# A change to a kernel

A Trainium2 kernel in raw Bass. Each change is traced through the code before it is run; then its result is given, and at the end why.

## The inputs

The reference program's inputs, by name, type and shape:

~~~text
x: float32 [6250, 256]
src: int32 [200000]
dst: int32 [200000]
edge_attr_3: float32 [200000, 3]
L0_gnn_W: float32 [256, 256]
L0_gnn_a_src: float32 [8, 32]
L0_gnn_a_dst: float32 [8, 32]
L0_gnn_edge_W: float32 [256, 3]
L0_gnn_edge_b: float32 [256]
L0_gnn_bias: float32 [256]
L0_ffn_Wr: float32 [256, 8]
L0_ffn_br: float32 [8]
L0_ffn_W1: float32 [8, 256, 512]
L0_ffn_b1: float32 [8, 512]
L0_ffn_W2: float32 [8, 512, 256]
L0_ffn_b2: float32 [8, 256]
L0_ffn_gamma: float32 [256]
L0_ffn_beta: float32 [256]
~~~

## The kernel

This version passes the check below. Parts that the changes do not touch are left out, as marked.

~~~python
from contextlib import ExitStack
import concourse.bass as bass
from concourse import mybir
F32, BF16, I32, U32 = mybir.dt.float32, mybir.dt.bfloat16, mybir.dt.int32, mybir.dt.uint32
ALU, ACT, AX = mybir.AluOpType, mybir.ActivationFunctionType, mybir.AxisListType
P = 128
N, E = 6250, 200000
D, H, HD = 256, 8, 32
EF = 3
FF, NX, TOPK = 512, 8, 2
LN_EPS = 1e-5
CAPACITY = float(-(-N * 5 // (4 * NX)))
# ... lines 13 to 18 left out
W = 4
SLOTS = P * W
Q = 16 // W
PAIRS = W // 2
EPP = -(-E // P)
PADS = P * EPP - E
ROWS_MAX = N + E // W + -(-PADS // W)
BLOCKS = -(-ROWS_MAX // P) // Q * Q + (Q if (-(-ROWS_MAX // P)) % Q else 0)
STEPS = BLOCKS // Q
GROUPS = -(-BLOCKS // P)
UNIT = 256
HALVES = SLOTS // UNIT
SUBS = 3
SUB = EPP // SUBS
assert SUB * SUBS == EPP and SLOTS == HALVES * UNIT and W == 2 * PAIRS
ROW = D + H
# ... lines 35 to 38 left out
KA = 3 * EF
KE = 3 * (KA + 1)
ITEMS = 2 * BLOCKS
ITILES = -(-ITEMS // P)
FIRSTS = NT * P
OUTSCR = FIRSTS + BLOCKS
NODE_ROWS = -(-(OUTSCR + ITEMS) // P) * P
# ... lines 46 to 50 left out
def merge_moments(nc, dve, stats, halves, moments, made, rows=(0, NT), before=0):
    r = slice(*rows)
    m0, v0, m1, v1 = (stats[:, r, i] for i in (1, 2, 4, 5))
    nc.vector.tensor_tensor(halves[:, 0, r], m0, m1, ALU.add).then_inc(made, 1)
    nc.vector.tensor_tensor(halves[:, 1, r], m0, m1, ALU.subtract).then_inc(made, 1)
# ... lines 56 to 61 left out
def spread(ap, n):
    return ap.unsqueeze(ap.ndim).broadcast_to([*ap.shape, n])
# ... lines 64 to 67 left out
    def sb(self, name, shape, dt=F32):
        return self.enter_context(self.nc.sbuf_tensor(name, shape, dt))
# ... lines 70 to 73 left out
def prologue(nc, a, scr, keep):
    with Scope(nc) as m:
        x_all = keep["x1"]
        dst_i = m.sb("dst_i", [P, EPP + 1], I32)
        src_i = m.sb("src_i", [P, EPP], I32)
        attr = m.sb("attr", [P, EPP * EF])
        work = m.sb("work", [P, 4, EPP])
# ... lines 81 to 86 left out
        unit_at = m.sb("unit_at", [P, GROUPS, HALVES])
        unit_half = m.sb("unit_half", [P, GROUPS * HALVES])
        reached = m.sb("reached", [P, GROUPS * HALVES])
        sub_f = m.sb("sub_f", [P, GROUPS * HALVES])
        sub_i = m.sb("sub_i", [P, GROUPS * HALVES], I32)
        signs = m.sb("signs", [P, GROUPS * HALVES])
        sign_out = m.sb("sign_out", [P, SUB])
        run_f = m.sb("run_f", [P, GROUPS * HALVES])
        run_i = m.sb("run_i", [P, GROUPS * HALVES], I32)
        slot_at = m.sb("slot_at", [P, HALVES, UNIT])
        row_at = m.sb("row_at", [P, GROUPS])
        base = m.sb("base", [P, GROUPS])
        base_mod = m.sb("base_mod", [P, GROUPS])
        tiny = m.sb("tiny", [P, 4])
        ro = m.sb("ro", [P, P, W + 1])
        flags = m.sb("flags", [P, P])
        parts = m.sb("parts", [P, KA, SLOTS], BF16)
        item = m.sb("item", [P, GROUPS, 2])
        item_to = m.sb("item_to", [P, GROUPS, 2])
        item_i = m.sb("item_i", [P, GROUPS, 2], I32)
# ... lines 107 to 113 stand in the diff
        stats = m.sb("stats", [P, NT, 6])
        moments = m.sb("moments", [P, NT, 2])
        halves = m.sb("halves", [P, 4, NT])
        std = m.sb("std", [P, NT])
        rstd = m.sb("rstd", [P, NT, 1])
        shift = m.sb("shift", [P, NT, 1])
        eps = m.sb("eps", [P, 1])
        xn = m.sb("xn", [P, 2, D])
        xnT = m.sb("xnT", [P, 2, 2, P])
        w_nat = m.sb("w_nat", [P, 2, D])
        w_ext = m.sb("w_ext", [P, 2, TABROW])
        a_diag = m.sb("a_diag", [P, 2, 2, H])
        a_col = m.sb("a_col", [P, 2, 2])
        out_rows = m.sb("out_rows", [P, NODE_RING, TABROW])
        enc_f = m.sb("enc_f", [KA + 1, D])
# ... lines 129 to 131 left out
        p_h = [m.ps(f"p_h{i}", [P, TABROW]) for i in range(2)]
        p_w = m.ps("p_w", [P, 512])
        p_small = m.ps("p_small", [P, 512])
        p_mask = m.ps("p_mask", [P, HALVES, UNIT], I32)
        p_v, p_last, p_carry = p_small[:, 0:4 * H], p_small[0:1, 64:64 + P], p_small[:, 256:257]
        p_corner = p_w[:, 0:SUBS * P].rearrange("p (s q) -> p s q", s=SUBS)
        npos, t1, t2, slot = (work[:, i, :] for i in range(4))
        compared = work[:, 1, :].bitcast(BF16)[:, 0:GROUPS * HALVES * SUBS * P]
        here = [work[:, 0, i * SLOTS:(i + 1) * SLOTS].rearrange("p (u s) -> p u s", u=HALVES) for i in range(2)]
        valid = work[:, 1, 0:SLOTS]
        ids = work[:, 1, SLOTS:2 * SLOTS].bitcast(I32)
        away = work[:, 1, 2 * SLOTS:3 * SLOTS]
        left = work[:, 2, 0:EF * SLOTS].rearrange("p (f s) -> p f s", f=EF)
        subs = attr[:, 0:GROUPS * HALVES * SUB].rearrange("p (c e) -> p c e", c=GROUPS * HALVES)
        words = rec[:, :, :].rearrange("p e w -> p (e w)")
# ... lines 147 to 153 stand in the diff
            last_down attr_copied rec_filled rec_stored slots_stored rec_pad_made corner_made cornered subs_at counted diag_made wT_made v_made wext_made stats_made moments_made
            std_made rstd_made shift_made xn_made xT_made xT_moved h_made rows_made enc_split run_at
            spread_out attr_hi attr_left attr_mid attr_made rows_out table_stored items_made items_stored items_loaded ends_made ends_stored
            dummy_made dummy_stored base_made""".split()
        s = {n: m.sem("s_" + n) for n in names}
        s.update({n: keep["pool_dma"][n] for n in ("enc_loaded", "enc_moved")})
        s_subs = keep["pool_dma"]["subs"]
        s_runs = [keep["pool_dma"][f"runs{i}"] for i in range(2)]
        s_stored = [m.sem(f"s_node_stored{i}") for i in range(NODE_RING)]
        s_x = [m.sem(f"s_x_loaded{i}") for i in range(X_PIECES)]
        keep["spent"] += [*(s[n] for n in names), *s_stored, *s_x]
        piece = (TILES - 1) // X_PIECES
        assert piece * X_PIECES == TILES - 1 and piece % 4 == 0
        block = m.enter_context(nc.Block())
        def node_loop(engine, first, step, last_step):
# ... lines 169 to 180 left out
        def _(sp):
# ... lines 182 to 187 left out
            sp.dma_start(src_i[0:whole, :], a["src"][0:whole * EPP].rearrange("(p e) -> p e", e=EPP)).then_inc(s["src_loaded"], 16)
            sp.dma_start(src_i[whole:P, 0:rest], a["src"][whole * EPP:E].rearrange("(p e) -> p e", p=1)).then_inc(s["src_loaded"], 16)
            flat = a["attr"].rearrange("e f -> (e f)")
            sp.dma_start(attr[0:whole, :], flat[0:whole * EPP * EF].rearrange("(p e) -> p e", p=whole)).then_inc(s["attr_loaded"], 16)
            sp.dma_start(attr[whole:P, 0:rest * EF], flat[whole * EPP * EF:E * EF].rearrange("(p e) -> p e", p=1)).then_inc(s["attr_loaded"], 16)
# ... lines 193 to 206 left out
            sp.dma_start(scr["rows"][DUMMY:DUMMY + 1, :], dummy[:, :]).then_inc(s["dummy_stored"], 16)
            def store(t, b, rows=slice(0, P)):
                sp.wait_ge(s["rows_made"], t + 1)
                to = block_of(scr["rows"].rearrange("(t p) n -> t p n", p=P), t)
                sp.dma_start(to[rows, :], out_rows[rows, b, :]).then_inc(s_stored[b], 16)
# ... lines 212 to 215 left out
            for g in range(GROUPS):
                n = min(P, BLOCKS - g * P)
# ... lines 218 to 222 left out
                sp.dma_start(scr["block_attr"].rearrange("c (b s) -> b c s", s=SLOTS)[b0:b0 + n, :, :], parts[0:n, :, :]).then_inc(s["table_stored"], 16)
            whole_groups = BLOCKS // P
# ... lines 225 to 229 left out
            sp.dma_start(keep["item_row"][:, 0:ITEMS], flat_items[0:ITEMS].partition_broadcast(P)).then_inc(s["items_loaded"], 16)
            for t in range(ITILES):
                n = min(P, ITEMS - t * P)
                sp.dma_start(keep["item_col"][0:n, t:t + 1], flat_items[t * P:t * P + n].rearrange("(p o) -> p o", o=1)).then_inc(s["items_loaded"], 16)
                sp.dma_start(keep["item_of"][0:n, t:t + 1], scr["item_of"].rearrange("b e -> (b e)")[t * P:t * P + n]
                             .rearrange("(p o) -> p o", o=1)).then_inc(s["items_loaded"], 16)
            sp.wait_ge(s["ends_made"], 1)
            sp.dma_start(scr["item_to"].rearrange("(o b) e -> o (b e)", o=1), end_i[:, :, :].rearrange("o b e -> o (b e)")).then_inc(s["ends_stored"], 16)
            sp.wait_ge(s["ends_stored"], 16)
            for t in range(ITILES):
                n = min(P, ITEMS - t * P)
                sp.dma_start(keep["item_to"][0:n, t:t + 1], scr["item_to"].rearrange("b e -> (b e)")[t * P:t * P + n]
                             .rearrange("(p o) -> p o", o=1)).then_inc(s["items_loaded"], 16)
            sp.wait_ge(s["items_loaded"], 16 * (1 + 3 * ITILES))
            sp.wait_ge(s["table_stored"], 48 * GROUPS)
            sp.wait_ge(s["dummy_stored"], 32)
        @block.gpsimd
        def _(pool):
            nc.gpsimd.iota(npos, pattern=[[-1, EPP]], base=0, channel_multiplier=-EPP,
                           allow_small_or_imprecise_dtypes=True).then_inc(s["consts_made"], 1)
            nc.gpsimd.memset(x_all[:, TILES - 1:NT, :], 0.0).then_inc(s["zeros_made"], 1)
            nc.gpsimd.memset(keep["ident"][:, :], 0.0).then_inc(s["ident_made"], 1)
            pool.wait_ge(s["ident_made"], 1)
            nc.gpsimd.affine_select(out=keep["ident"][:, :], in_=keep["ident"][:, :], compare_op=ALU.not_equal, fill=1.0, base=0,
                                    pattern=[[-1, P]], channel_multiplier=1).then_inc(s["ident_made"], 1)
            for g in range(GROUPS):
                ins = nc.gpsimd.iota(unit_at[:, g, :], pattern=[[UNIT, HALVES]], base=g * P * SLOTS, channel_multiplier=SLOTS,
                                     allow_small_or_imprecise_dtypes=True)
            ins.then_inc(s["consts_made"], 1)
            nc.gpsimd.memset(ones[:, :], 1.0).then_inc(s["consts_made"], 1)
            nc.gpsimd.memset(eps[:, :], LN_EPS).then_inc(s["consts_made"], 1)
            nc.gpsimd.iota(slot_at[:, :, :], pattern=[[UNIT, HALVES], [1, UNIT]], base=0, channel_multiplier=SLOTS,
                           allow_small_or_imprecise_dtypes=True).then_inc(s["consts_made"], 1)
            nc.gpsimd.iota(row_at[:, :], pattern=[[P * P, GROUPS]], base=0, channel_multiplier=P,
# ... lines 264 to 271 stand in the diff
                for f in range(EF):
                    pool.dma_start(enc_f[EF * i + f:EF * i + f + 1, :], a["edge_W"].rearrange("n f -> f n")[f:f + 1, :],
                                   allow_slow_non_contiguous=True).then_inc(s["enc_loaded"], 16)
            pool.dma_start(enc_f[KA:KA + 1, :], a["edge_b"].rearrange("(o n) -> o n", o=1)).then_inc(s["enc_loaded"], 16)
            pool.wait_ge(s["slots_stored"], 16)
            pool.wait_ge(s["subs_at"], 1)
            pool.wait_ge(s["attr_copied"], 1)
            for c in range(GROUPS * HALVES):
                pool.indirect_dma_start(subs[:, c, :], None, scr["slots"],
                                        bass.IndirectOffsetOnAxis(ap=sub_i[:, c:c + 1], axis=0)).then_inc(s_subs, 16)
            def gather_runs(g):
                for u in range(HALVES):
                    pool.indirect_dma_start(runs[:, g % 2, u, :, :].rearrange("p s w -> p (s w)"), None, scr["records"],
                                            bass.IndirectOffsetOnAxis(ap=run_i[:, g * HALVES + u:g * HALVES + u + 1], axis=0)
                                            ).then_inc(s_runs[g % 2], 16)
            pool.wait_ge(s["enc_split"], 4)
            for j in range(3):
                pool.dma_start(keep["expander"][KA * j:KA * (j + 1), :], enc_p[0:KA, j, :]).then_inc(s["enc_moved"], 16)
                pool.dma_start(keep["expander"][3 * KA + j:3 * KA + j + 1, :], enc_p[KA:KA + 1, j, :]).then_inc(s["enc_moved"], 16)
            pool.wait_ge(s["run_at"], 1)
            pool.wait_ge(s["rec_stored"], 32)
            gather_runs(0)
            gather_runs(1)
            for g in range(GROUPS):
                pool.wait_ge(s["spread_out"], g + 1)
                if g:
                    pool.wait_ge(s["table_stored"], 48 * g)
                of = runs[:, g % 2, :, :, 2:2 + EF].rearrange("p u s f -> p f (u s)")
                nc.gpsimd.tensor_copy(parts[:, 0:EF, :], of).then_inc(s["attr_hi"], 1)
                pool.wait_ge(s["attr_left"], g + 1)
                nc.gpsimd.tensor_copy(parts[:, EF:2 * EF, :], left).then_inc(s["attr_mid"], 1)
                if g + 2 < GROUPS:
# ... lines 304 to 309 stand in the diff
            pe.wait_ge(s["ident_made"], 2)
            for i in range(2):
                for o in range(2):
                    last = nc.tensor.transpose(p_w[:, (2 * i + o) * P:(2 * i + o + 1) * P],
                                               w_nat[:, o, i * P:(i + 1) * P], keep["ident"][:, :])
            last.then_inc(s["wT_made"], 1)
            pe.wait_ge(s["diag_made"], 2)
            for i in range(2):
                for o in range(2):
                    last = nc.tensor.matmul(p_v[:, i * 2 * H:(i + 1) * 2 * H], w_nat[:, o, i * P:(i + 1) * P],
                                            a_diag[:, o, :, :].rearrange("p i h -> p (i h)"), start=(o == 0), stop=(o == 1))
            last.then_inc(s["v_made"], 1)
            for n, (col, made) in enumerate(((t1, FIRST_LAST_AT), (t1, ROW_LAST_AT))):
                pe.wait_ge(s["table"], made)
                nc.tensor.transpose(p_last, col[:, EPP - 1:EPP], keep["ident"][:, :]).then_inc(s["last_up"], 1)
                pe.wait_ge(s["table"], made + 1)
                nc.tensor.transpose(p_carry, carry_row[0:1, n, 0:P], keep["ident"][0:1, 0:1]).then_inc(s["last_down"], 1)
            pe.wait_ge(s["consts_made"], 3)
# ... lines 328 to 330 left out
            def transpose_tile(t, b):
# ... lines 332 to 334 left out
                for i in range(2):
                    last = nc.tensor.transpose(p_xT[b][:, i, :], xn[:, b, i * P:(i + 1) * P], keep["ident"][:, :])
                last.then_inc(s["xT_made"], 1)
            def project_tile(t, b):
# ... lines 339 to 341 left out
                for i in range(2):
                    last = nc.tensor.matmul(p_h[b][:, :], xnT[:, b, i, :], w_ext[:, i, :], start=(i == 0), stop=(i == 1))
                last.then_inc(s["h_made"], 1)
# ... lines 345 to 354 left out
        def _(act):
            act.dma_start(w_nat[:, :, :], a["W"].rearrange("(c p) n -> p c n", p=P)).then_inc(s["w_loaded"], 16)
            for half in range(2):
                for i, name in enumerate(("a_src", "a_dst")):
                    v = a[name].rearrange("h (d o) -> (h d) o", o=1)[half * P:(half + 1) * P, :]
                    act.dma_start(a_col[:, half, i:i + 1], v).then_inc(s["w_loaded"], 16)
            act.wait_ge(s["attr_loaded"], 32)
            nc.scalar.copy(rec[:, :, 2:2 + EF], attr[:, :].rearrange("p (e f) -> p e f", f=EF)).then_inc(s["attr_copied"], 1)
            act.wait_ge(s["dst_loaded"], 48)
            nc.scalar.copy(rec[:, :, 2 + EF], dst_i[:, 1:EPP + 1]).then_inc(s["rec_filled"], 1)
            act.wait_ge(s["table"], SLOT_AT)
            nc.scalar.copy(rec[:, :, 0], slot).then_inc(s["rec_filled"], 1)
            act.wait_ge(s["subs_at"], 1)
            act.wait_ge(s_subs, 16 * GROUPS * HALVES)
            for c in range(GROUPS * HALVES):
                if c:
                    act.wait_ge(s["counted"], c)
                ins = nc.scalar.activation(sign_out[:, :], subs[:, c, :], ACT.Sign, bias=unit_half[:, c:c + 1], scale=-1.0,
# ... lines 373 to 379 stand in the diff
                    act.wait_ge(s["xT_made"], t - 1)
                nc.scalar.activation(xn[:, b, :], at(x_all, t), ACT.Identity, bias=at(shift, t), scale=at(rstd, t)).then_inc(s["xn_made"], 1)
            def move_transposed(t, b):
                act.wait_ge(s["xT_made"], t + 1)
                if not early(t, 2):
                    act.wait_ge(s["h_made"], t - 1)
                nc.scalar.copy(xnT[:, b, :, :], p_xT[b][:, :, :]).then_inc(s["xT_moved"], 1)
            def make_rows(t, b, stored):
                act.wait_ge(s["h_made"], t + 1)
                if not early(t, NODE_RING):
                    act.wait_ge(s_stored[b], stored * 16)
                nc.scalar.copy(out_rows[:, b, :], p_h[b % 2][:, :]).then_inc(s["rows_made"], 1)
            def first():
                normalize(0, 0)
                normalize(1, 1)
# ... lines 395 to 409 left out
        def _(dve):
# ... lines 411 to 413 left out
            nc.vector.memset(src_i[low, EPP - PADS:EPP], DUMMY).then_inc(s["pads"], 1)
            nc.vector.memset(attr[low, (EPP - PADS) * EF:EPP * EF], 0.0).then_inc(s["pads"], 1)
# ... lines 416 to 425 left out
            for half in range(2):
                for q in range(P // HD):
                    last = nc.vector.tensor_copy(a_diag[q * HD:(q + 1) * HD, half, :, half * (P // HD) + q],
                                                 a_col[q * HD:(q + 1) * HD, half, :])
            last.then_inc(s["diag_made"], 1)
            count = [0]
            def link(ins):
                count[0] += 1
                ins.then_inc(s["table"], 1)
                dve.wait_ge(s["table"], count[0])
# ... lines 436 to 439 left out
            dve.wait_ge(s["consts_made"], 1)
            link(nc.vector.tensor_tensor(t2, dst_i[:, 1:EPP + 1], dst_i[:, 0:EPP], ALU.subtract))
# ... lines 442 to 448 left out
            link(nc.vector.scalar_tensor_tensor(t1, t1, carry[:, 0:1], npos, ALU.min, ALU.subtract))
            floor_of(slot, t1, W, (W - 1) / 2 / W)
            link(nc.vector.scalar_tensor_tensor(slot, slot, -float(W), t1, ALU.mult, ALU.add))
            link(nc.vector.scalar_tensor_tensor(t2, slot, 0.0, t2, ALU.is_equal, ALU.max))
# ... lines 453 to 455 left out
            link(nc.vector.tensor_tensor_scan(carry_row[:, 1, 1:P + 1], p_last, carry_row[:, 1, 0:1].broadcast_to([1, P]), 0.0, ALU.add, ALU.add))
            dve.wait_ge(s["last_down"], 2)
            link(nc.vector.tensor_scalar(prefix[:, :], p_carry, float(W), -float(W), ALU.mult, ALU.add))
            link(nc.vector.scalar_tensor_tensor(t1, t1, float(W), slot, ALU.mult, ALU.add))
            link(nc.vector.tensor_scalar(slot, t1, prefix[:, 0:1], None, ALU.add))
            assert count[0] == SLOT_AT
            for i in range(SUBS):
                nc.vector.tensor_scalar(corner[:, i, :], keep["ident"][:, :], slot[:, i * SUB:i * SUB + 1], None, ALU.mult).then_inc(s["corner_made"], 1)
            dve.wait_ge(s["src_loaded"], 32)
            packed = t1.bitcast(I32)
            link(nc.vector.tensor_scalar(packed, dst_i[:, 1:EPP + 1], P - 1, 13, ALU.bitwise_and, ALU.logical_shift_left))
            nc.vector.tensor_tensor(rec_i[:, :, 1], packed, src_i[:, :], ALU.add).then_inc(s["rec_filled"], 1)
            dve.wait_ge(s["wT_made"], 1)
            nc.vector.tensor_copy(w_ext[:, :, 0:D], p_w[:, :].rearrange("p (i n) -> p i n", i=2)).then_inc(s["wext_made"], 1)
            dve.wait_ge(s["v_made"], 1)
# ... lines 471 to 477 stand in the diff
            link(nc.vector.tensor_tensor(comp, p_w[:, 0:SUBS * P].unsqueeze(1).broadcast_to([P, units, SUBS * P]),
                                         spread(u_flat, SUBS * P), ALU.is_le))
            link(nc.vector.tensor_reduce(reached[:, :], comp, AX.X, ALU.add))
            link(nc.vector.tensor_scalar(sub_f[:, :], reached[:, :], -1.0, 0.0, ALU.add, ALU.max))
            nc.vector.tensor_copy(sub_i[:, :], sub_f[:, :]).then_inc(s["subs_at"], 1)
            link(nc.vector.tensor_scalar(run_f[:, :], sub_f[:, :], float(SUB), SUB / 2 - 1, ALU.mult, ALU.add))
            dve.wait_ge(s["enc_loaded"], 160)
            nc.vector.tensor_copy(enc_p[:, 0, :], enc_f[:, :]).then_inc(s["enc_split"], 1)
            dve.wait_ge(s["enc_split"], 1)
            nc.vector.tensor_tensor(enc_left[:, :], enc_f[:, :], enc_p[:, 0, :], ALU.subtract).then_inc(s["enc_split"], 1)
            dve.wait_ge(s["enc_split"], 2)
            nc.vector.tensor_copy(enc_p[:, 1, :], enc_left[:, :]).then_inc(s["enc_split"], 1)
            dve.wait_ge(s["enc_split"], 3)
            nc.vector.tensor_tensor(enc_p[:, 2, :], enc_left[:, :], enc_p[:, 1, :], ALU.subtract).then_inc(s["enc_split"], 1)
            def measure(t):
# ... lines 493 to 500 left out
            dve.wait_ge(s["counted"], units)
# ... lines 502 to 510 left out
            def expand(g):
                far = float(g * P * SLOTS)
                run = runs[:, g % 2, :, :, :]
                dve.wait_ge(s_runs[g % 2], 16 * HALVES * (g // 2 + 1))
                b, row = base[:, g:g + 1], tiny[:, 0:1]
                floor_of(row, run[:, 0, 0, 0:1], W, (W - 1) / 2 / W)
                link(nc.vector.tensor_tensor(tiny[:, 1:2], run[:, 0, 0, REC - 1:REC], row, ALU.subtract))
# ... lines 518 to 523 left out
                while way:
                    to = here[n % 2]
                    link(nc.vector.scalar_tensor_tensor(p_mask[:, :, :], held, far + way, slot_at[:, :, :], ALU.subtract, ALU.is_ge))
# ... lines 527 to 529 left out
                    link(nc.vector.copy_predicated(run[:, :, way:, 1:REC - 1][:, :, ::-1, :],
                                                   spread(moved, REC - 2)[:, :, ::-1, :],
# ... lines 532 to 537 left out
                link(nc.vector.scalar_tensor_tensor(valid, flat_held, far, slot_at[:, :, :].rearrange("p u s -> p (u s)"),
                                                    ALU.subtract, ALU.is_equal))
                code = run.bitcast(I32)[:, :, :, 1].rearrange("p u s -> p (u s)")
# ... lines 541 to 543 left out
                link(nc.vector.scalar_tensor_tensor(away, ids, float(DUMMY), valid, ALU.subtract, ALU.mult))
                link(nc.vector.tensor_scalar(ro[:, :, 0:W].bitcast(I32), away.rearrange("p (r k) -> p r k", k=W), float(DUMMY), None, ALU.add))
# ... lines 546 to 548 left out
                link(nc.vector.tensor_scalar(place, near, base_mod[:, g:g + 1], None, ALU.subtract))
# ... lines 550 to 560 left out
                nc.vector.tensor_tensor(left, of, parts[:, 0:EF, :], ALU.subtract).then_inc(s["attr_left"], 1)
                nc.vector.memset(tiny[:, 3:4], 0.0).then_inc(s["rows_out"], 1)
                dve.wait_ge(s["attr_mid"], g + 1)
                nc.vector.tensor_tensor(parts[:, 2 * EF:3 * EF, :], left, parts[:, EF:2 * EF, :], ALU.subtract).then_inc(s["attr_made"], 1)
            for g in range(GROUPS):
# ... lines 566 to 569 left out
            link(nc.vector.tensor_tensor(item_to[:, :, 1], item[:, :, 1], block_f[:, :], ALU.subtract))
            link(nc.vector.tensor_tensor(item_to[:, :, 1], item_to[:, :, 1], last_new[:, :], ALU.mult))
            link(nc.vector.tensor_tensor(item_to[:, :, 1], item_to[:, :, 1], block_f[:, :], ALU.add))
            nc.vector.tensor_copy(item_i[:, :, 1], item_to[:, :, 1]).then_inc(s["items_made"], 1)
            nc.vector.tensor_copy(item_i[:, :, 0], block_f[:, :]).then_inc(s["items_made"], 1)
            link(nc.vector.tensor_tensor(item[:, :, 1], item[:, :, 1], block_f[:, :], ALU.add))
            link(nc.vector.tensor_tensor(item[:, :, 1], item[:, :, 1], last_ok[:, :], ALU.mult))
            nc.vector.tensor_tensor(item[:, :, 1], item[:, :, 1], block_f[:, :], ALU.subtract).then_inc(s["items_made"], 1)
            dve.wait_ge(s["items_loaded"], 16 * (1 + 2 * ITILES))
            row = keep["item_row"]
            nc.vector.memset(row[:, ITEMS:], -BIG)
            pairs = row[:, 0:ITEMS].rearrange("p (b e) -> p b e", e=2)
            nc.vector.tensor_copy(keep["base_i"][0:1, :], pairs[0:1, :, 0])
            link(nc.vector.memset(keep["item_flags"][:, :], -BIG))
            link(nc.vector.tensor_tensor(keep["item_flags"][:, 1:ITEMS], row[0:H, 1:ITEMS], row[0:H, 0:ITEMS - 1], ALU.not_equal))
# ... lines 585 to 601 stand in the diff
class Step:
    def __init__(self, s):
        self.s = s
    def of(self, i, u):
        self.par = u
        self.turn = i
        return self
    def next(self):
        return Step(self.s + 1).of(self.turn + (1 if self.par else 0), 1 - self.par)
    def prev(self):
        return Step(self.s - 1).of(self.turn - (0 if self.par else 1), 1 - self.par)
    def since(self, n):
        return not isinstance(self.s, int) or self.s >= n
def straight(k):
    return Step(k).of(k // RING, k % RING)
def edge_loop(nc, a, scr, keep):
    with Scope(nc) as m:
        rec = m.sb("rec_in", [P, RING, Q, W + 1])
        rec_i = rec[:, :, :, :].bitcast(I32)
# ... lines 621 to 642 left out
        p_sum = [m.ps(f"p_sum{i}", [P, 512]) for i in range(2)]
# ... lines 644 to 656 left out
        def loop(engine, body, last):
# ... lines 658 to 663 left out
            last()
# ... lines 665 to 669 left out
        def _(sp):
            def load_rows(q):
# ... lines 672 to 676 left out
                rows = scr["block_rows"].rearrange("(n q) (r w) -> n r q w", q=Q, w=W + 1)
                v = rows[q.s, :, :, :] if isinstance(q.s, int) else rows[bass.ds(q.s, 1), :, :, :].rearrange("o r q w -> (o r) q w")
# ... lines 679 to 686 left out
            def load_flags(q):
                if q.since(RING):
                    sp.wait_ge(s["tops"], q.prev().s)
                rows = scr["block_flags"].rearrange("(n q) r -> n q r", q=Q)
                v = block_of(rows, q.s)
                for b in range(Q):
                    sp.dma_start(flags[H * b:H * (b + 1), q.par, 0:P], v[b:b + 1, :].broadcast_to([H, P])).then_inc(s_flags[q.par], 16)
            def load_windows(q):
                for b in range(Q):
# ... lines 696 to 698 left out
                    sp.dma_start(win[:, q.par, b, :], scr["rows"][bass.ds(node, P), :]).then_inc(s_win[q.par], 16)
# ... lines 700 to 713 left out
            def last():
# ... lines 715 to 723 left out
            loop(nc.sync, body, last)
        @block.gpsimd
        def _(pool):
            def gather(q):
                pool.wait_ge(s_rec[q.par], 16 * (q.turn + 1))
                nc.gpsimd.sem_inc(s["waited_by_pool"], 1)
                for b in range(Q):
# ... lines 731 to 733 left out
                    for k in range(W):
                        pool.indirect_dma_start(src[:, q.par, b, k, :], None, scr["rows"],
# ... lines 736 to 739 left out
        def _(pe):
            def front(q, b):
# ... lines 742 to 749 left out
                for half in range(PAIRS):
                    if PAIRS * b + half >= len(p_enc) or q.since(1):
                        pe.wait_ge(s["prod"], PAIRS * n + half + 1 - len(p_enc))
                    for j in range(2):
                        k = 2 * half + j
                        slots = attrT[:, q.par, b, :].rearrange("c (r k) -> c k r", k=W)[:, k, :]
                        last = nc.tensor.matmul(p_enc[(PAIRS * b + half) % len(p_enc)][:, j, :], slots, keep["expander"][:, :], start=True, stop=True)
                    last.then_inc(s["enc"], 1)
# ... lines 758 to 770 left out
            def add_up(q, b):
# ... lines 772 to 775 left out
                for k in range(W):
                    last = nc.tensor.matmul(p_sum[b % 2][:, 0:ROW], hot[:, q.par, b, :], weighted[:, b, k, :], start=(k == 0), stop=(k == W - 1))
                last.then_inc(s["summed"], 1)
# ... lines 779 to 795 left out
            def last():
# ... lines 797 to 801 left out
            loop(nc.tensor, body, last)
        @block.scalar
        def _(act):
# ... lines 805 to 839 left out
            def move_sums(q, b):
# ... lines 841 to 846 left out
                nc.scalar.copy(sums[:, q.par, b, :], p_sum[b % 2][:, 0:ROW]).then_inc(s["sums"], 1)
# ... lines 848 to 890 left out
            def last():
# ... lines 892 to 896 left out
                act.wait_ge(s["stored"], 16 * BLOCKS)
# ... lines 898 to 901 left out
            loop(nc.scalar, body, last)
        @block.vector
        def _(dve):
# ... lines 905 to 938 left out
            def fall(q):
# ... lines 940 to 942 left out
                nc.vector.tensor_tensor(below[:, :, :, :], score[:, :, :, :], row_of(p_back).unsqueeze(2).broadcast_to([P, Q, W, H]),
                                        ALU.subtract).then_inc(s["below"], 1)
            def weigh(q, b):
# ... lines 946 to 948 left out
                nc.vector.tensor_tensor(heads(weighted[:, b, :, 0:D]), heads(src[:, q.par, b, :, 0:D]),
                                        spread(weighted[:, b, :, D:ROW], HD), ALU.mult).then_inc(s["weighted"], 1)
# ... lines 951 to 972 left out
            def last():
                body(straight(STEPS - 2))
                body(straight(STEPS - 1), False)
            nc.vector.memset(attrT[:, :, :, :], 1.0).then_inc(s["ones_set"], 1)
            nc.vector.memset(flags[:, :, :], 0.0).then_inc(s["ones_set"], 1)
            dve.wait_ge(s["ones_set"], 2)
            for b in range(Q):
                front(straight(0), b)
            loop(nc.vector, body, last)
def merge_blocks(nc, scr, keep):
    with Scope(nc) as m:
        x = m.sb("item_tops", [H, STEPS, Q, 2])
        run = m.sb("item_run", [H, ITEMS])
        tops = m.sb("chain_tops", [H, ITEMS])
        scale = m.sb("item_scale", [H, ITEMS])
        scales = m.sb("item_scales", [P, ITILES, H])
# ... lines 989 to 994 stand in the diff
        names = "tops_in parts_in twice run tops fall scale turned scales made chained whole last_up over put".split()
        s = {n: m.sem("m_" + n) for n in names}
        flat = x[:, :, :, :].rearrange("h n q e -> h (n q e)")
        last_n = ITEMS - (ITILES - 1) * P
        rows = lambda t: P if t < ITILES - 1 else last_n
        block = m.enter_context(nc.Block())
        @block.sync
        def _(sp):
            for q in range(Q):
                sp.dma_start(x[:, :, q, :], keep["tops"][q * H:(q + 1) * H, :, :]).then_inc(s["tops_in"], 16)
        @block.gpsimd
        def _(pool):
            for t in range(ITILES):
                n = rows(t)
                pool.indirect_dma_start(parts[0:n, t, :], None, scr["nodes"],
                                        bass.IndirectOffsetOnAxis(ap=keep["item_of"][0:n, t:t + 1], axis=0)).then_inc(s["parts_in"], 16)
            for t in range(ITILES):
                n = rows(t)
                pool.wait_ge(s["whole"], t + 1)
                pool.indirect_dma_start(scr["nodes"], bass.IndirectOffsetOnAxis(ap=keep["item_to"][0:n, t:t + 1], axis=0),
                                        whole[0:n, t, :], None).then_inc(s["put"], 16)
# ... lines 1016 to 1021 stand in the diff
            dve.wait_ge(s["twice"], 1)
            fl = keep["item_flags"]
            nc.vector.tensor_tensor_scan(run[:, :], fl[:, 0:ITEMS], flat, -BIG, ALU.add, ALU.max).then_inc(s["run"], 1)
            dve.wait_ge(s["run"], 1)
# ... lines 1026 to 1031 stand in the diff
            dve.wait_ge(s["parts_in"], 16 * ITILES)
            for t in range(ITILES):
                n = rows(t)
                dve.wait_ge(s["scales"], t + 1)
                nc.vector.tensor_tensor(parts[0:n, t, 0:D].rearrange("p (h d) -> p h d", h=H), parts[0:n, t, 0:D].rearrange("p (h d) -> p h d", h=H),
                                        spread(scales[0:n, t, :], HD), ALU.mult)
                nc.vector.tensor_tensor(parts[0:n, t, D:ROW], parts[0:n, t, D:ROW], scales[0:n, t, :], ALU.mult).then_inc(s["made"], 1)
            for t in range(ITILES - 1):
                dve.wait_ge(s["last_up"], t + 1)
                nc.vector.tensor_copy(over[:, t, :], p_over[:, :]).then_inc(s["over"], 1)
        @block.scalar
        def _(act):
            act.wait_ge(s["fall"], 1)
            nc.scalar.activation(scale[:, :], run[:, :], ACT.Exp).then_inc(s["scale"], 1)
            for t in range(ITILES):
                act.wait_ge(s["chained"], t + 1)
                nc.scalar.copy(whole[0:rows(t), t, :], p_sum[t % 2][0:rows(t), :]).then_inc(s["whole"], 1)
        @block.tensor
        def _(pe):
            pe.wait_ge(s["scale"], 1)
            for t in range(ITILES):
                n = rows(t)
                nc.tensor.transpose(p_scales[0:n, t, :], scale[:, t * P:t * P + n], keep["ident"][0:H, 0:H]).then_inc(s["turned"], 1)
            for t in range(ITILES):
                n = rows(t)
# ... lines 1057 to 1066 stand in the diff
                    nc.tensor.matmul(p_over[:, :], keep["ident"][:, P - 1:P], whole[:, t, :], start=True, stop=True).then_inc(s["last_up"], 1)
EXP_AT = (3, 17, 24)
INDEX_AT = 22
def epilogue(nc, a, scr, keep, out):
    hidden = FF // P
    blocks = -(-N // (2 * P))
    last_cols = N - (blocks - 1) * 2 * P
    assert last_cols <= P and NT == 2 * blocks and TOPK == 2 and NT % 10 == 0 and (TILES - 1) % 8 == 0
    firsts = [(t0, t0 + 10) for t0 in range(0, NT, 10)]
    lasts = [(t0, t0 + 8 if t0 + 9 < TILES else TILES) for t0 in range(0, TILES - 1, 8)]
    with Scope(nc) as m:
        x1 = keep["x1"]
        acc = m.sb("acc", [P, NT, ROW])
        moe = acc[:, :, 0:D]
        x2T = m.sb("x2T", [P, 2, NT * P])
        fresh = m.sb("fresh", [P, 2, D])
# ... lines 1083 to 1105 left out
        r_ = {n: m.sb("r_" + n, [1, w], dt) for n, w, dt in (
            ("br", NX, F32), ("logits", NX, F32), ("top", 1, F32), ("d", NX, F32), ("e", NX, F32), ("sum", 1, F32),
            ("p", NX, F32), ("load", NX, F32), ("q", NX, F32), ("over", NX, F32), ("under", NX, F32),
# ... lines 1109 to 1121 left out
        def _(sp):
# ... lines 1123 to 1141 left out
            def store(t, rows=P):
                dst = out[t * P:t * P + rows, :] if isinstance(t, int) else out[bass.ds(t * P, P), :]
                sp.wait_ge(s["result"], t + 1)
                sp.dma_start(dst, at(x1, t)[0:rows, :]).then_inc(s["stored"], 16)
# ... lines 1146 to 1150 left out
        def _(pool):
            def add_bias(rows):
                t0, t1 = rows
# ... lines 1154 to 1162 left out
            for rows in firsts:
                add_bias(rows)
# ... lines 1165 to 1176 left out
        def _(pe):
            def turn(t, b):
# ... lines 1179 to 1181 left out
                for i in range(2):
                    last = nc.tensor.transpose(p_T[b][:, i, :], normed[:, b, i * P:(i + 1) * P], keep["ident"][:, :])
                last.then_inc(s["x2T"], 1)
# ... lines 1185 to 1192 left out
            for i in range(2):
                last = nc.tensor.matmul(p_r[0:1, 0:NX], mean[:, i:i + 1], wr[:, i, :], start=(i == 0), stop=(i == 1))
            last.then_inc(s["logits"], 1)
# ... lines 1196 to 1198 left out
            def up(j, cols=2 * P):
                for n in range(TOPK * hidden):
# ... lines 1201 to 1203 left out
                    for i in range(2):
                        x = x2T[:, i, j * 2 * P:j * 2 * P + cols] if isinstance(j, int) else x2T[:, i, bass.ds(j * 2 * P, cols)]
                        last = nc.tensor.matmul(p_up[n % 4][:, 0:cols], w1[:, k, i, f * P:(f + 1) * P], x, start=(i == 0), stop=(i == 1))
                    last.then_inc(s["up"], 1)
            def down(j, b, tiles=2):
                for u in range(tiles):
# ... lines 1210 to 1212 left out
                    for n in range(TOPK * hidden):
                        k, f = n // hidden, n % hidden
                        last = nc.tensor.matmul(p_y[u][:, :], act_h[:, b, n, u * P:(u + 1) * P], w2[:, k, f, :], start=(n == 0), stop=(n == TOPK * hidden - 1))
                    last.then_inc(s["down"], 1)
# ... lines 1217 to 1229 left out
        def _(act):
# ... lines 1231 to 1237 left out
            def deviations(rows, merged, groups, made):
                t0, t1 = rows
# ... lines 1240 to 1279 left out
        def _(dve):
# ... lines 1281 to 1287 left out
            def attend(t, b):
                nc.vector.tensor_tensor(heads(fresh[:, b, :]), heads(at(acc, t)[:, 0:D]),
                                        spread(at(inverse, t), HD), ALU.mult).then_inc(s["gnn"], 1)
# ... lines 1291 to 1297 left out
            def first_norm(t, b):
# ... lines 1299 to 1301 left out
                nc.vector.tensor_scalar(normed[:, b, :], at(x1, t), moments[:, bass.ds(t, 1), 0], at(rstd, t),
                                        ALU.subtract, ALU.mult).then_inc(s["x2"], 1)
# ... lines 1304 to 1338 left out
            def link(ins):
                count[0] += 1
                ins.then_inc(s["small"], 1)
                dve.wait_ge(s["small"], count[0])
            def softmax(to, of, w, n):
                link(nc.vector.tensor_reduce(r_["top"][:, :], of, AX.X, ALU.max))
                link(nc.vector.tensor_scalar(r_["d"][:, 0:w], of, r_["top"][:, 0:1], None, ALU.subtract))
# ... lines 1346 to 1355 left out
            link(nc.vector.tensor_scalar(r_["over"][:, :], r_["load"][:, :], CAPACITY, None, ALU.is_gt))
            link(nc.vector.tensor_scalar(r_["under"][:, :], r_["load"][:, :], CAPACITY, None, ALU.is_le))
            link(nc.vector.tensor_scalar(r_["q"][:, :], r_["q"][:, :], 1.0, None, ALU.min))
            link(nc.vector.tensor_tensor(r_["q"][:, :], r_["q"][:, :], r_["over"][:, :], ALU.mult))
# ... lines 1360 to 1381 left out
            def finish(tiles):
                for b, t in enumerate(tiles):
# ... lines 1384 to 1386 left out
                    nc.vector.tensor_scalar(normed[:, b, :], at(moe, t), mean_t, at(rstd, t), ALU.subtract, ALU.mult).then_inc(s["normed"], 1)
# ... lines 1388 to 1426 left out
_INS = {"x": "x", "src": "src", "dst": "dst", "attr": "edge_attr_3", "W": "L0_gnn_W", "a_src": "L0_gnn_a_src",
# ... lines 1428 to 1430 left out
def build(nc, a, out):
    def dram(name, shape, dt=F32):
        return nc.dram_tensor("t_" + name, shape, dt, kind="Internal").ap()
    scr = dict(rows=dram("node_rows", (NT * P, TABROW)), slots=dram("edge_slots", (P * SUBS, SUB)),
               records=dram("edge_records", (P * EPP + UNIT, REC)), block_rows=dram("block_rows", (BLOCKS, P * (W + 1))),
               block_flags=dram("block_flags", (BLOCKS, P)), block_attr=dram("block_attr", (KA, BLOCKS * SLOTS), BF16),
               items=dram("items", (GROUPS * P, 2)), item_of=dram("item_of", (GROUPS * P, 2), I32),
               item_to=dram("item_to", (BLOCKS, 2), I32), nodes=dram("node_sums", (NODE_ROWS, ROW)))
    with Scope(nc) as m:
        pool_dma = {n: m.sem("s_pool_" + n) for n in ("enc_loaded", "enc_moved", "subs", "runs0", "runs1")}
        whole = dict(spent=[], pool_dma=pool_dma, ident=m.sb("ident", [P, P]), x1=m.sb("x1", [P, NT, D]))
        edge_part(nc, a, scr, whole)
        epilogue(nc, a, scr, whole, out)
def edge_part(nc, a, scr, whole):
    with Scope(nc) as m:
        keep = dict(
            whole, node_at=m.sb("node_at", [P, P]), expander=m.sb("expander", [KE, D], BF16),
            base_i=m.sb("base_i", [1, BLOCKS], I32), tops=m.sb("block_tops", [Q * H, STEPS, 2]),
# ... lines 1449 to 1455 stand in the diff
        merge_blocks(nc, scr, keep)
def kernel(**inputs):
    import numpy as np
    import concourse.bacc as bacc
    from concourse.bass_utils import run_bass_kernel_spmd
    nc = bacc.Bacc("TRN2", target_bir_lowering=False, num_devices=1)
    arrays, args = {}, {}
    for short, name in _INS.items():
        v = np.ascontiguousarray(inputs[name])
        arrays["in_" + name] = v
        args[short] = nc.dram_tensor("in_" + name, v.shape, mybir.dt.from_np(v.dtype), kind="ExternalInput").ap()
    out = nc.dram_tensor("out_x", (N, D), F32, kind="ExternalOutput").ap()
    build(nc, args, out)
    r = run_bass_kernel_spmd(nc, [arrays], core_ids=[0])
    return r.results[0]["out_x"]
~~~

## The check

Each version is built for the chip and then run in the instruction-level simulator with its race detector on. The run must end, and the outputs must be finite and agree with the reference within bounds. A version can fail by a data race, a semaphore race, a deadlock, NaN or inf, wrong values, a read of memory that it has not written, or a refusal by the build. The simulator fills memory that was never written with NaN and refuses most reads of bytes that still belong to an earlier tile.

## Change 1, to the kernel above

~~~diff
--- before.py
+++ after.py
@@ -107,7 +107,6 @@
         block_f = m.sb("block_f", [P, GROUPS])
         last_ok = m.sb("last_ok", [P, GROUPS])
         last_new = m.sb("last_new", [P, GROUPS])
-        end_to = m.sb("end_to", [1, BLOCKS, 2])
         dummy = m.sb("no_node", [1, TABROW])
         ones = m.sb("ones", [P, P])
         zero = m.sb("zero", [P, ROW])
@@ -147,7 +146,9 @@
         runs = words[:, 0:2 * HALVES * UNIT * REC].rearrange("p (b u s w) -> p b u s w", b=2, u=HALVES, w=REC)
         rec_i = rec[:, :, :].bitcast(I32)
         end_f = dst_i[0:1, 0:BLOCKS].bitcast(F32)
-        end_i = src_i[0:1, 0:ITEMS].rearrange("o (b e) -> o b e", e=2)
+        end_t = work[0:1, 2, 0:BLOCKS]
+        end_to = attr[0:1, 0:ITEMS].rearrange("o (b e) -> o b e", e=2)
+        end_i = attr[0:1, ITEMS:2 * ITEMS].bitcast(I32).rearrange("o (b e) -> o b e", e=2)
         assert 3 * SLOTS <= EPP and GROUPS * HALVES * SUBS * P <= 2 * EPP
         assert 2 * HALVES * UNIT <= EPP and GROUPS * HALVES * SUB <= EPP * EF
         names = """pads dst_loaded src_loaded attr_loaded w_loaded zeros_made consts_made ident_made table last_up
@@ -264,8 +265,6 @@
                            allow_small_or_imprecise_dtypes=True).then_inc(s["consts_made"], 1)
             nc.gpsimd.iota(block_f[:, :], pattern=[[P, GROUPS]], base=FIRSTS, channel_multiplier=1,
                            allow_small_or_imprecise_dtypes=True).then_inc(s["consts_made"], 1)
-            nc.gpsimd.iota(end_to[:, :, :], pattern=[[2, BLOCKS], [1, 2]], base=OUTSCR, channel_multiplier=0,
-                           allow_small_or_imprecise_dtypes=True).then_inc(s["consts_made"], 1)
             nc.gpsimd.iota(keep["node_at"][:, :], pattern=[[1, P]], base=0, channel_multiplier=0,
                            allow_small_or_imprecise_dtypes=True).then_inc(s["consts_made"], 1)
             for i in range(3):
@@ -304,6 +303,9 @@
                     pool.wait_ge(s["rows_out"], g + 1)
                     gather_runs(g + 2)
             pool.wait_ge(s["enc_moved"], 96)
+            pool.wait_ge(s["counted"], GROUPS * HALVES)
+            nc.gpsimd.iota(end_to, pattern=[[2, BLOCKS], [1, 2]], base=OUTSCR, channel_multiplier=0,
+                           allow_small_or_imprecise_dtypes=True).then_inc(s["consts_made"], 1)
         @block.tensor
         def _(pe):
             pe.wait_ge(s["w_loaded"], 80)
@@ -373,7 +375,7 @@
                                            accum_out=signs[:, c:c + 1])
                 ins.then_inc(s["counted"], 1)
             act.wait_ge(s["moments_made"], 6)
-            act.wait_ge(s["consts_made"], 9)
+            act.wait_ge(s["consts_made"], 8)
             nc.scalar.activation(std[:, :], moments[:, :, 1], ACT.Sqrt, bias=eps[:, 0:1]).then_inc(s["std_made"], 1)
             def normalize(t, b):
                 if not early(t, 2):
@@ -471,7 +473,7 @@
             nc.vector.tensor_copy(w_ext[:, :, D:TABROW], p_v.rearrange("p (i n) -> p i n", i=2)).then_inc(s["wext_made"], 1)
             dve.wait_ge(s["cornered"], 1)
             units = GROUPS * HALVES
-            dve.wait_ge(s["consts_made"], 9)
+            dve.wait_ge(s["consts_made"], 8)
             u_flat = unit_at[:, :, :].rearrange("p g u -> p (g u)")
             link(nc.vector.tensor_scalar(unit_half[:, :], u_flat, 0.5, None, ALU.add))
             comp = compared.rearrange("p (c q) -> p c q", c=units)
@@ -585,17 +587,13 @@
             nc.vector.tensor_scalar(keep["item_flags"][:, 1:ITEMS], keep["item_flags"][:, 1:ITEMS], -BIG, None, ALU.mult)
             link(nc.vector.tensor_tensor(keep["item_twice"][:, :], pairs[0:H, :, 1], pairs[0:H, :, 0], ALU.is_equal))
             nc.vector.tensor_scalar(keep["item_twice"][:, :], keep["item_twice"][:, :], -BIG, None, ALU.mult)
-            for t in range(ITILES):
-                n = min(P, ITEMS - t * P)
-                nc.vector.tensor_scalar(keep["together"][0:n, t, :], row[0:n, t * P:(t + 1) * P], keep["item_col"][0:n, t:t + 1], None, ALU.is_equal)
-                if t:
-                    nc.vector.tensor_scalar(keep["goes_on"][0:1, t, :], row[0:1, t * P:(t + 1) * P], row[0:1, t * P - 1:t * P], None, ALU.is_equal)
             nc.vector.memset(end_f[:, BLOCKS - 1:BLOCKS], 1.0)
             link(nc.vector.tensor_tensor(end_f[:, 0:BLOCKS - 1], pairs[0:1, 1:BLOCKS, 0], pairs[0:1, 0:BLOCKS - 1, 0], ALU.not_equal))
+            dve.wait_ge(s["consts_made"], 9)
             nc.vector.tensor_copy(end_i[:, :, 1], end_to[:, :, 1])
-            link(nc.vector.tensor_tensor(sign_out[0:1, 0:BLOCKS], pairs[0:1, :, 0], end_to[:, :, 0], ALU.subtract))
-            link(nc.vector.tensor_tensor(sign_out[0:1, 0:BLOCKS], sign_out[0:1, 0:BLOCKS], end_f[:, :], ALU.mult))
-            nc.vector.tensor_tensor(end_i[:, :, 0], sign_out[0:1, 0:BLOCKS], end_to[:, :, 0], ALU.add).then_inc(s["ends_made"], 1)
+            link(nc.vector.tensor_tensor(end_t, pairs[0:1, :, 0], end_to[:, :, 0], ALU.subtract))
+            link(nc.vector.tensor_tensor(end_t, end_t, end_f[:, :], ALU.mult))
+            nc.vector.tensor_tensor(end_i[:, :, 0], end_t, end_to[:, :, 0], ALU.add).then_inc(s["ends_made"], 1)
             dve.wait_ge(s["ends_made"], 1)
 FIRST_LAST_AT, ROW_LAST_AT, SLOT_AT = 3, 11, 15
 RING = 2
@@ -989,6 +987,8 @@
         parts = m.sb("item_parts", [P, ITILES, ROW])
         whole = m.sb("chain_sums", [P, ITILES, ROW])
         over = m.sb("carried", [1, ITILES, ROW])
+        together = m.sb("together", [P, ITILES, P])
+        goes_on = m.sb("goes_on", [1, ITILES - 1, P])
         p_scales = m.ps("p_scales", [P, ITILES, H])
         p_sum = [m.ps(f"p_chain{i}", [P, ROW]) for i in range(2)]
         p_over = m.ps("p_over", [1, ROW])
@@ -1016,6 +1016,9 @@
             pool.wait_ge(s["put"], 16 * ITILES)
         @block.vector
         def _(dve):
+            row = keep["item_row"]
+            ends = row[0:1, 0:(ITILES - 1) * P].rearrange("o (t p) -> o t p", p=P)[:, :, P - 1]
+            nc.vector.tensor_tensor(goes_on[:, :, :], row[0:1, P:].rearrange("o (t p) -> o t p", p=P), spread(ends, P), ALU.is_equal)
             dve.wait_ge(s["tops_in"], 16 * Q)
             odd = flat.rearrange("h (b e) -> h b e", e=2)[:, :, 1]
             nc.vector.tensor_tensor(odd, odd, keep["item_twice"][:, :], ALU.add).then_inc(s["twice"], 1)
@@ -1026,6 +1029,9 @@
             nc.vector.tensor_tensor_scan(tops[:, ::-1], fl[:, 1:ITEMS + 1][:, ::-1], run[:, ::-1], -BIG, ALU.add, ALU.max).then_inc(s["tops"], 1)
             dve.wait_ge(s["tops"], 1)
             nc.vector.tensor_tensor(run[:, :], flat, tops[:, :], ALU.subtract).then_inc(s["fall"], 1)
+            for t in range(ITILES):
+                n = rows(t)
+                nc.vector.tensor_scalar(together[0:n, t, :], row[0:n, t * P:(t + 1) * P], keep["item_col"][0:n, t:t + 1], None, ALU.is_equal)
             dve.wait_ge(s["turned"], ITILES)
             for t in range(ITILES):
                 nc.vector.tensor_copy(scales[0:rows(t), t, :], p_scales[0:rows(t), t, :]).then_inc(s["scales"], 1)
@@ -1057,10 +1063,10 @@
                 pe.wait_ge(s["made"], t + 1)
                 if t > 1:
                     pe.wait_ge(s["whole"], t - 1)
-                last = nc.tensor.matmul(p_sum[t % 2][0:n, :], keep["together"][0:n, t, 0:n], parts[0:n, t, :], start=True, stop=(t == 0))
+                last = nc.tensor.matmul(p_sum[t % 2][0:n, :], together[0:n, t, 0:n], parts[0:n, t, :], start=True, stop=(t == 0))
                 if t:
                     pe.wait_ge(s["over"], t)
-                    last = nc.tensor.matmul(p_sum[t % 2][0:n, :], keep["goes_on"][0:1, t, 0:n], over[0:1, t - 1, :], start=False, stop=True)
+                    last = nc.tensor.matmul(p_sum[t % 2][0:n, :], goes_on[0:1, t - 1, 0:n], over[0:1, t - 1, :], start=False, stop=True)
                 last.then_inc(s["chained"], 1)
                 if t < ITILES - 1:
                     pe.wait_ge(s["whole"], t + 1)
@@ -1449,7 +1455,6 @@
             item_row=m.sb("item_row", [P, ITILES * P]), item_col=m.sb("item_col", [P, ITILES]),
             item_of=m.sb("item_of_in", [P, ITILES], I32), item_to=m.sb("item_to_in", [P, ITILES], I32),
             item_flags=m.sb("item_flags", [H, ITEMS + 1]), item_twice=m.sb("item_twice", [H, BLOCKS]),
-            together=m.sb("together", [P, ITILES, P]), goes_on=m.sb("goes_on", [1, ITILES, P]),
         )
         prologue(nc, a, scr, keep)
         edge_loop(nc, a, scr, keep)
~~~

### Trace

1. The hunks in order.
 - `end_to` loses its own tensor.
 - `end_t` becomes row 2 of `work` on partition 0. `end_to` and `end_i` become views of `attr` on partition 0.
 - The Pool iota for `end_to` leaves the constants section.
 - That iota reappears at the end of the Pool program, behind `counted`, still incrementing `consts_made`.
 - ACT's wait on `consts_made` goes from 9 to 8.
 - DVE's wait goes from 9 to 8.
 - The prologue loses the `together`/`goes_on` loop, gains a `consts_made` wait for 9, and uses `end_t` in place of `sign_out`.
 - `merge_blocks` allocates `together` and `goes_on` (ITILES-1 tiles).
 - DVE there computes `goes_on` first, and `together` after `fall`.
 - PE reads the new tensors, with `goes_on` at index t-1.
 - `edge_part` drops both from `keep`.

2. Sizes. EPP = ceil(200000/128) = 1563 and PADS = 64. ROWS_MAX = 6250+50000+16 = 56266, so 440 blocks, and 440 is a multiple of Q = 4. Hence BLOCKS 440, GROUPS 4, ITEMS 880, ITILES 7, HALVES 2, SUB 521. `attr` holds 4689 floats per partition. `end_to` takes columns 0 to 879 and `end_i` 880 to 1759, so both fit and are disjoint. `end_t` takes 440 of 1563 columns of `work`.

3. Counting `consts_made`. Pool increments: npos 1, unit_at 2, ones 3, eps 4, slot_at 5, row_at 6, block_f 7, node_at 8, and the moved iota 9. ACT and DVE at 8 therefore mean "through node_at", everything they needed without `end_to`. PE's wait for 3 still means npos, unit_at and ones. All increments come from one queue, which the Trainium skill describes as strict FIFO, with an instruction complete only when all eight cores are done. Does the ninth increment let an earlier wait pass on the wrong event? It sits after many waits at the end of the same program, so it cannot stand in for any of the first eight.

4. Does the moved iota overwrite `attr` while somebody still needs it? `subs` is `attr[:, 0:4168]`, so columns 0 to 1759 of partition 0 overlap chunks 0 to 3 (chunk 3 is 1563 to 2083). The original attribute data is read by `nc.scalar.copy(rec[:, :, 2:2 + EF], attr...)`, which increments `attr_copied`. Pool waits for it before gathering into `subs`. ACT waits `s_subs, 16 * GROUPS * HALVES` = 128, so all eight gathers have landed. It then reads `subs[:, c, :]` for c = 0 to 7, each raising `counted`. Pool waits `counted` >= 8 before the iota: every gather write and every Sign read is finished. The DVE zeroing of `attr` goes to `low`, at the pad columns from 4497 (4689 - 192), far from 0 to 1759. This overlap closes.

5. DVE's own writes into `attr` through `end_i`. The printed `dve.wait_ge(s["counted"], units)` with units = 8 precedes the group loop, and `consts_made` 9 follows a Pool wait on the same event. The first write, `end_i[:, :, 1]`, comes after both. It reads `end_to[:, :, 1]`, written by the iota that raises the semaphore to 9. Later reads of `end_to[:, :, 0]` follow that wait too. SP stores `end_i` only after `ends_made`, raised by the last writer. The column-1 copy is earlier on the same DVE, and two linked instructions with waits lie between. SP sees both columns.

6. `end_t` against `left`. `left` is `work[:, 2, 0:1536]`, so the 440 columns overlap it. The last readers in group 3 are Pool's copy into `parts[:, EF:2*EF]`, which raises `attr_mid` to 4, and DVE's subtraction raising `attr_made`. DVE waits `attr_mid` >= 4 before that subtraction, and several linked waits follow before `end_t` is written. `t2`, the other name of the row, belongs to the early table phase. Each of the two `end_t` writes is a `link`, so the in-place multiply and the final add read settled values. The overlap is ordered.

7. Could the late iota deadlock? Pool's end needs `enc_moved` 96 from its own DMAs and `counted` 8 from ACT. ACT needs `s_subs`, `subs_at` and its own previous counts for those, none of which needs the ninth increment. DVE asks for 9 only after all groups and after `items_loaded` >= 16*(1+14) = 240. SP's loads for that count need the item stores, not `ends_made`. Pool's last `attr_mid` is issued before the iota wait, so DVE's group loop is not held. No cycle appears.

8. The removed prologue loop carried no increment and no wait. The neighbouring `end_f` memset and linked compare remain, and the memset is followed by linked instructions before `end_f` is read. The item flags on either side are not touched by the removal.

9. `goes_on` values. `row[0:1, P:]` has 896-128 = 768 columns, viewed as [1,6,128]. `ends` takes columns 127, 255, ..., 767, shape [1,6]; `spread` makes [1,6,128]. Entry t-1 compares columns t*128 onwards with column t*128-1. For t = 1 that is column 127; for t = 3, column 383; for t = 6, columns 768 to 895 against 767. These equal the old values, and PE's `goes_on[0:1, t - 1, 0:n]` matches, with n = 112 last. Both inputs start at partition 0 in SBUF, so the quadrant hazard of VectorE does not arise.

10. Are `item_row` and `item_col` alive in the merge? Both stay in `keep`. The tail `row[:, ITEMS:]` was memset in the prologue, and SP's final `items_loaded` wait for 16*22 covers `item_col`. The printed edge loop writes neither. `item_of` and `item_to` already cross the same boundary. For the last tile n = 112, and `together` writes partitions 0 to 111, exactly those PE reads.

11. Does PE read `together` before it is written? PE waits `made` >= t+1. `made` is raised on DVE in the scaling loop, after all seven `together` instructions and after the `turned` wait. `goes_on` is the first DVE instruction, and PE's read follows both `made` and `over` >= t. The Trainium skill gives VectorE as a strict FIFO queue, with the next operation normally starting after the pipe empties; the later instruction's increment thus covers these writes. For t = 0 no `goes_on` is read.

12. Could inserting `together` between `fall` and `turned` block anything? `fall` is raised first, ACT makes `scale`, PE transposes, and the seven compares wait for nobody. No cycle.

13. Space and names. The prologue and edge loop shrink. The merge gains 3584 + 3072 bytes per partition, but 7168 bytes left `keep`, so its total falls. The local `row` does not shadow the lambda `rows`. The iota writes SBUF fp32 from Pool, with values up to 6840+879, exact in fp32.

14. Weighing. The riskiest new access is the iota over `attr` beneath `subs`; Pool's `counted` >= 8 closes it. No fault was found on the printed lines, so the forecast is that the version passes.

Verdict before the run: it passes the check (chance of passing: 90 in 100).

### Result

The version passed the check.

## Why change 1 passed

A near version deadlocked:

~~~text
DeadlockException: Deadlock detected!
simulate(): machine quiescent with 34 timeline(s) still parked — deadlock:
  core 0 I-4529: parked on SemWait { wait: SyncWait { sync_type: semaphore, id: 220, ant_name: Some("m_whole"), wait_mode: sem_ge_imm, wait_value: Some(1), wait_reg: None }, receive_overhead_ns: 8 }
  core 0 I-4605: parked on SemWait { wait: SyncWait { sync_type: semaphore, id: 221, ant_name: Some("m_last_up"), wait_mode: sem_ge_imm, wait_value: Some(1), wait_reg: None }, receive_overhead_ns: 7 }
[cut]
~~~

From that version to this one:

~~~diff
--- before.py
+++ after.py
@@ -149,5 +149,5 @@
         end_t = work[0:1, 2, 0:BLOCKS]
         end_to = attr[0:1, 0:ITEMS].rearrange("o (b e) -> o b e", e=2)
-        end_i = src_i[0:1, 0:ITEMS].rearrange("o (b e) -> o b e", e=2)
+        end_i = attr[0:1, ITEMS:2 * ITEMS].bitcast(I32).rearrange("o (b e) -> o b e", e=2)
         assert 3 * SLOTS <= EPP and GROUPS * HALVES * SUBS * P <= 2 * EPP
         assert 2 * HALVES * UNIT <= EPP and GROUPS * HALVES * SUB <= EPP * EF
@@ -1064,8 +1064,9 @@
                 if t > 1:
                     pe.wait_ge(s["whole"], t - 1)
-                nc.tensor.matmul(p_sum[t % 2][0:n, :], together[0:n, t, 0:n], parts[0:n, t, :], start=True, stop=(t == 0))
+                last = nc.tensor.matmul(p_sum[t % 2][0:n, :], together[0:n, t, 0:n], parts[0:n, t, :], start=True, stop=(t == 0))
                 if t:
                     pe.wait_ge(s["over"], t)
-                    nc.tensor.matmul(p_sum[t % 2][0:n, :], goes_on[0:1, t - 1, 0:n], over[0:1, t - 1, :], start=False, stop=True).then_inc(s["chained"], 1)
+                    last = nc.tensor.matmul(p_sum[t % 2][0:n, :], goes_on[0:1, t - 1, 0:n], over[0:1, t - 1, :], start=False, stop=True)
+                last.then_inc(s["chained"], 1)
                 if t < ITILES - 1:
                     pe.wait_ge(s["whole"], t + 1)
~~~

The change could most easily have broken at the PE chain in `merge_blocks`. Every trip t from 0 to 6 must raise `chained` once, because ACT waits `chained` >= t + 1 before copying `p_sum` into `whole`. After each trip but the last, PE itself waits `whole` >= t + 1.

On trip 0 the branch `if t:` is skipped. The count still rises because `last` names the first matmul and `last.then_inc(s["chained"], 1)` stands after the branch.

The near version put the increment on the `goes_on` matmul inside `if t:`. Trip 0 then raised nothing: ACT waited for `chained` >= 1 and PE for `whole` >= 1, which only ACT raises. The message shows I-4529 parked on `m_whole` at 1, a wait that both PE and Pool make, and I-4605 on `m_last_up` at 1, a wait that only DVE makes. The ACT wait on `chained` is not among the lines printed; it follows from the code.

The deciding rule comes from the code: a count that each trip raises by at most one, and that is awaited at t + 1 for every trip t, must be raised on every trip. The move of `end_i` from `src_i` to `attr` has no part in this message; alone it was not run.

The `attr` reuse holds by `pool.wait_ge(s["counted"], GROUPS * HALVES)`.

The trace in hindsight. The forecast was right. Step 4 decides the `attr` reuse: eight raises of `counted` stand before the moved iota. There is a gap: steps 9, 11 and 12 rewrite or order PE's operands but never count `chained`, where the near version hung; trip 0 depends on `last` being the first matmul. Step 11 leans on the pipe emptying, although the Trainium skill warns that this is no data-visibility fence; the simulator's pass shows only that its race detector accepted that order, and the chip was not run. Step 10's claim on the edge loop covers printed lines only, and several of its lines are left out. The pass settles the doubts over `end_t`, the late iota and space for the simulator and build.

To carry over. When a matmul chain with a branch for trips after the first is rewritten, count the increments on trip 0 against the waiter's first value, as well as checking the new operands.
